# Move the three FFN weight loads from the head of the scalar queue to the start of the staged loop, behind the first edge gathers, and move the tensor engine's wait for them to the first expert layer

A Trainium2 kernel in raw Bass, reviewed for correctness before it was run.

## The reference

~~~python
import numpy as np
import jax
import jax.numpy as jnp
def _softmax(x, axis=-1):
    return jax.nn.softmax(x, axis=axis)
def _gelu(x):
    return jax.nn.gelu(x, approximate=True)
def _silu(x):
    return jax.nn.silu(x)
def _sigmoid(x):
    return jax.nn.sigmoid(x)
def _layernorm(x, axis=-1, eps=1e-05):
    m = jnp.mean(x, axis=axis, keepdims=True)
    v = jnp.var(x, axis=axis, keepdims=True)
    return (x - m) / jnp.sqrt(v + eps)
def _scatter_add(tgt, idx, src, axis=0):
    return tgt.at[idx].add(src)
def _segment_sum(src, seg, n):
    return jax.ops.segment_sum(src, seg, n)
kernel_name = 'mk_gnn_ffn_d1_gnn_r8_b69f6c'
def setup_inputs(seed: int=0):
    np.random.seed(seed)
    _w = jnp.asarray
    def _rec_inputs():
        import jax
        import jax.numpy as jnp
        _gk = jax.random.key(seed)
        x = 3.789e-05 + 1 * jax.random.normal(jax.random.fold_in(_gk, 1), (6250, 256), jnp.float32)
        _s = jax.random.randint(jax.random.fold_in(_gk, 2), (50000,), 0, 6250, jnp.int32)
        _d = jax.random.randint(jax.random.fold_in(_gk, 3), (50000,), 0, 6250, jnp.int32)
        _loop = jnp.arange(6250, dtype=jnp.int32)
        src = jnp.concatenate([_s, _d, _loop])
        dst = jnp.concatenate([_d, _s, _loop])
        _o = jnp.argsort(dst, stable=True)
        src = src[_o]
        dst = dst[_o]
        edge_attr3_1x1 = jax.random.uniform(jax.random.fold_in(_gk, 12), (106250, 1, 1), jnp.float32, 0.0, 0.999998)
        return (x, src, dst, edge_attr3_1x1)
    x, src, dst, edge_attr3_1x1 = _rec_inputs()
    def _L0_gnn_setup():
        import jax, jax.numpy as jnp
        import numpy as np
        N, F_IN, H, OUT, E = (4000, 256, 4, 64, 64000)
        NEG_SLOPE = 0.2
        key = jax.random.key(seed)
        ks = jax.random.split(key, 7)
        return {'feat': jax.random.normal(ks[0], (N, F_IN), dtype=jnp.float32), 'dist': jax.random.uniform(ks[1], (E, 1, 1), dtype=jnp.float32), 'W': jax.random.normal(ks[2], (F_IN, H * OUT), dtype=jnp.float32) * (1.0 / np.sqrt(F_IN)), 'w_att_src': jax.random.normal(ks[3], (1, H, OUT), dtype=jnp.float32) * 0.1, 'w_att_dst': jax.random.normal(ks[4], (1, H, OUT), dtype=jnp.float32) * 0.1, 'src': jax.random.randint(ks[5], (E,), 0, N, dtype=jnp.int32), 'dst': jax.random.randint(ks[6], (E,), 0, N, dtype=jnp.int32)}
    _L0_gnn_all = _L0_gnn_setup()
    _L0_gnn_in = {k: v for k, v in _L0_gnn_all.items() if k in ('W', 'w_att_src', 'w_att_dst')}
    del _L0_gnn_all
    def _L0_ffn_setup():
        import jax, jax.numpy as jnp
        import numpy as np
        BN_EPS = 0.001
        def _bn(h, g, b, m, v):
            return g * (h - m) * jax.lax.rsqrt(v + BN_EPS) + b
        key = jax.random.key(seed)
        ks = jax.random.split(key, 8)
        B, F, Df = (256, 64, 256)
        E, H, D = (8, 256, 256)
        s1 = 1.0 / np.sqrt(Df)
        s2 = 1.0 / np.sqrt(H)
        return {'x': jax.random.normal(ks[0], (B, F, Df), jnp.float32), 'Wr': jax.random.normal(ks[1], (Df, E), jnp.float32) * s1, 'br': jnp.zeros((E,), jnp.float32), 'W1': jax.random.normal(ks[2], (E, Df, H), jnp.float32) * s1, 'b1': jnp.zeros((E, H), jnp.float32), 'g1': jnp.ones((E, H), jnp.float32), 'be1': jnp.zeros((E, H), jnp.float32), 'm1': jnp.zeros((E, H), jnp.float32), 'v1': jnp.ones((E, H), jnp.float32), 'W2': jax.random.normal(ks[3], (E, H, H), jnp.float32) * s2, 'b2': jnp.zeros((E, H), jnp.float32), 'g2': jnp.ones((E, H), jnp.float32), 'be2': jnp.zeros((E, H), jnp.float32), 'm2': jnp.zeros((E, H), jnp.float32), 'v2': jnp.ones((E, H), jnp.float32), 'Wo': jax.random.normal(ks[4], (E, H, D), jnp.float32) * s2, 'bo': jnp.zeros((E, D), jnp.float32)}
    _L0_ffn_all = _L0_ffn_setup()
    _L0_ffn_in = {k: v for k, v in _L0_ffn_all.items() if k in ('Wr', 'br', 'W1', 'b1', 'g1', 'be1', 'm1', 'v1', 'W2', 'b2', 'g2', 'be2', 'm2', 'v2', 'Wo', 'bo')}
    del _L0_ffn_all
    return {'x': x, 'src': src, 'dst': dst, 'edge_attr3_1x1': edge_attr3_1x1, 'L0_gnn_W': _L0_gnn_in['W'], 'L0_gnn_w_att_src': _L0_gnn_in['w_att_src'], 'L0_gnn_w_att_dst': _L0_gnn_in['w_att_dst'], 'L0_ffn_Wr': _L0_ffn_in['Wr'], 'L0_ffn_br': _L0_ffn_in['br'], 'L0_ffn_W1': _L0_ffn_in['W1'], 'L0_ffn_b1': _L0_ffn_in['b1'], 'L0_ffn_g1': _L0_ffn_in['g1'], 'L0_ffn_be1': _L0_ffn_in['be1'], 'L0_ffn_m1': _L0_ffn_in['m1'], 'L0_ffn_v1': _L0_ffn_in['v1'], 'L0_ffn_W2': _L0_ffn_in['W2'], 'L0_ffn_b2': _L0_ffn_in['b2'], 'L0_ffn_g2': _L0_ffn_in['g2'], 'L0_ffn_be2': _L0_ffn_in['be2'], 'L0_ffn_m2': _L0_ffn_in['m2'], 'L0_ffn_v2': _L0_ffn_in['v2'], 'L0_ffn_Wo': _L0_ffn_in['Wo'], 'L0_ffn_bo': _L0_ffn_in['bo']}
def reference(x, src, dst, edge_attr3_1x1, L0_gnn_W, L0_gnn_w_att_src, L0_gnn_w_att_dst, L0_ffn_Wr, L0_ffn_br, L0_ffn_W1, L0_ffn_b1, L0_ffn_g1, L0_ffn_be1, L0_ffn_m1, L0_ffn_v1, L0_ffn_W2, L0_ffn_b2, L0_ffn_g2, L0_ffn_be2, L0_ffn_m2, L0_ffn_v2, L0_ffn_Wo, L0_ffn_bo):
    import jax
    import jax.numpy as jnp
    def _L0_gnn_ref(feat, dist, W, w_att_src, w_att_dst, src, dst):
        import jax, jax.numpy as jnp
        import numpy as np
        N, F_IN, H, OUT, E = (4000, 256, 4, 64, 64000)
        NEG_SLOPE = 0.2
        n = feat.shape[0]
        ft = (feat @ W).reshape(n, H, OUT)
        e_src = jnp.sum(ft * w_att_src, axis=-1, keepdims=True)
        e_dst = jnp.sum(ft * w_att_dst, axis=-1, keepdims=True)
        e = e_src[src] + e_dst[dst]
        e = jnp.where(e >= 0, e, NEG_SLOPE * e)
        emax = jax.ops.segment_max(e, dst, num_segments=n)
        ex = jnp.exp(e - emax[dst])
        denom = jax.ops.segment_sum(ex, dst, num_segments=n)
        a = ex / denom[dst] * dist
        m = ft[src] * a
        out = jax.ops.segment_sum(m, dst, num_segments=n)
        return out.reshape(n, H * OUT)
    def _L0_ffn_ref(x, Wr, br, W1, b1, g1, be1, m1, v1, W2, b2, g2, be2, m2, v2, Wo, bo):
        import jax, jax.numpy as jnp
        import numpy as np
        BN_EPS = 0.001
        def _bn(h, g, b, m, v):
            return g * (h - m) * jax.lax.rsqrt(v + BN_EPS) + b
        feat = jnp.mean(x, axis=0)
        w = jax.nn.softmax(feat @ Wr + br, axis=-1)
        h = jnp.einsum('bfd,edh->bfeh', x, W1) + b1
        h = jax.nn.relu(_bn(h, g1, be1, m1, v1))
        h = jnp.einsum('bfeh,ehk->bfek', h, W2) + b2
        h = jax.nn.relu(_bn(h, g2, be2, m2, v2))
        y = jnp.einsum('bfeh,ehd->bfed', h, Wo) + bo
        return jnp.einsum('bfed,fe->bfd', y, w)
    x = x + _L0_gnn_ref(_layernorm(x, axis=-1), edge_attr3_1x1, L0_gnn_W, L0_gnn_w_att_src, L0_gnn_w_att_dst, src, dst)
    x = x + _L0_ffn_ref(_layernorm(x, axis=-1)[None], L0_ffn_Wr, L0_ffn_br, L0_ffn_W1, L0_ffn_b1, L0_ffn_g1, L0_ffn_be1, L0_ffn_m1, L0_ffn_v1, L0_ffn_W2, L0_ffn_b2, L0_ffn_g2, L0_ffn_be2, L0_ffn_m2, L0_ffn_v2, L0_ffn_Wo, L0_ffn_bo)[0]
    return x
_drawn_inputs = setup_inputs
def setup_inputs(seed=0):
    import zlib
    import numpy as np
    out = dict(_drawn_inputs(seed))
    spreads = {'L0_ffn_br': (0.0, 0.1),
     'L0_ffn_b1': (0.0, 0.325),
     'L0_ffn_g1': (1.0, 0.2),
     'L0_ffn_be1': (0.0, 0.331),
     'L0_ffn_m1': (0.0, 0.322),
     'L0_ffn_v1': (1.0, 0.6),
     'L0_ffn_b2': (0.0, 0.1),
     'L0_ffn_g2': (1.0, 0.2),
     'L0_ffn_be2': (0.0, 0.1),
     'L0_ffn_m2': (0.0, 0.1),
     'L0_ffn_v2': (1.0, 0.569),
     'L0_ffn_bo': (0.0, 0.1)}
    factors = {}
    for name, (base, spread) in spreads.items():
        noise = np.random.default_rng([zlib.crc32(name.encode()), seed]).standard_normal(out[name].shape)
        drawn = base * np.exp(spread * noise) if base else spread * noise
        out[name] = jnp.asarray(drawn.astype(out[name].dtype))
    for name, factor in factors.items():
        out[name] = (out[name] * factor).astype(out[name].dtype)
    return out
~~~

## The kernel before

This version passed the check below.

Parts that the change does not touch are left out, as marked.

~~~python
from contextlib import ExitStack
import concourse.bass as bass
from concourse import mybir
ALU = mybir.AluOpType
ACT = mybir.ActivationFunctionType
AX = mybir.AxisListType
F32 = mybir.dt.float32
I32 = mybir.dt.int32
U32 = mybir.dt.uint32
F32R = mybir.dt.float32r
BF16 = mybir.dt.bfloat16
P = 128
NT = 125
D = 256
KC = D // P
H = 4
DH = D // H
ROW = D + H
ROWX = ROW + H
TE = 18
WIN = P * TE
TH = TE * H
EX = 8
SLOPE = 0.2
LN_EPS = 1e-5
BN_EPS = 1e-3
BIG = 1e37
TINY = 1e-30
RING = 2
CHUNKS = 4
TC = TE // 2
PARTS = 3
NCOL = PARTS * H + 1
YS = EX + 1
SMALL_RUN = 6
MAXIMA_STEPS = 16
SUMS_STEPS = 16
GATE_STEPS = 3
class Pair:
# ... lines 40 to 48 left out
    def par(self):
        return self.off % 2
    def begins(self, d):
        return isinstance(self.k, int) and self.off < d
    def within(self, count):
# ... lines 54 to 77 left out
class Chain:
# ... lines 79 to 85 left out
    def settle(self, alone=None):
        self.eng.wait_ge(self.sem, self.base + self.count)
        if alone is not None:
            self.eng.sem_inc(alone, 1)
def gnn_ffn_kernel(nc, x, src, dst, dist, W, att_src, att_dst, Wr, br, W1, b1, g1, be1, m1, v1, W2, b2, g2, be2,
                   m2, v2, Wo, bo, out):
    N = x.shape[0]
    E = src.shape[0]
    TILES = N // NT
    NP = TILES // 2
    EB = E // NT
    assert NP * 2 * NT == N and EB * NT == E and TILES + 1 <= P and NP >= 4
    EPAD = (-(E + WIN)) % P
    PADDED = E + WIN + EPAD
    with ExitStack() as ctx:
        def sb(name, shape, dt=F32):
            return ctx.enter_context(nc.sbuf_tensor(name, shape, dt))
        def bank(name):
            return ctx.enter_context(nc.psum_tensor(name, [P, 512], F32))
        def sem(name):
            return ctx.enter_context(nc.semaphore(name))
        table = nc.dram_tensor("table", [N, ROW], F32, kind="Internal").ap()
        src_pad = nc.dram_tensor("src_pad", [PADDED], I32, kind="Internal").ap()
        dst_pad = nc.dram_tensor("dst_pad", [PADDED + P], I32, kind="Internal").ap()
        dist_pad = nc.dram_tensor("dist_pad", [PADDED], F32, kind="Internal").ap()
# ... lines 111 to 123 left out
        neg_fill = sb("neg_fill", [P, TE], I32)
        w1 = sb("w1", [P, EX * KC, D])
        w2 = sb("w2", [P, EX * KC, D])
        wo = sb("wo", [P, EX * KC, D])
        wr = sb("wr", [P, KC, EX])
        br_row = sb("br_row", [1, EX])
# ... lines 130 to 188 left out
        attn_in, small_in, pads_src = sem("attn_in"), sem("small_in"), sem("pads_src")
        weights_in = sem("weights_in")
        consts = sem("consts")
        dve_step = sem("dve_step")
# ... lines 193 to 203 left out
        setup_done = sem("setup_done")
        passed = sem("passed")
        win_in = [sem("win_in0"), sem("win_in1")]
        x_in = [sem("x_in0"), sem("x_in1")]
        dst_row_in = sem("dst_row_in")
        rows_in = [sem("rows_in0"), sem("rows_in1")]
        esrc_kept = sem("esrc_kept")
        ends_ready, onehot_kept = sem("ends_ready"), sem("onehot_kept")
# ... lines 212 to 225 left out
        table2 = nc.dram_tensor("table2", [N, ROW], F32, kind="Internal").ap()
        CH = -(-E // P)
# ... lines 228 to 251 left out
        MAX_STEPS, SUM_STEPS, TILE_STEPS = 3, 5, 5
# ... lines 253 to 260 left out
        XALL = RING * 2 * TE * ROW - (NP - 2) * 2 * D
# ... lines 262 to 275 left out
        J = TILES + 1
# ... lines 277 to 284 left out
        PER_WIN = 16 * 6
        PER_ROWS = 16 * 2 * TE
        @block.sync
        def _(sp):
# ... lines 289 to 291 left out
            def load_x(g):
                if g.begins(2):
                    target = x_first[0:NT, g.par, :, :]
                else:
                    sp.wait_ge(t_x[g.par], g.half * 16)
                    sp.sem_inc(passed, 1)
                    target = x_all[0:NT, bass.ds((g.n - 2) * 2 * D, 2 * D)].rearrange("p (u d) -> p u d", u=2)
                sp.dma_start(target, x_pairs[g.n]).then_inc(t_x[g.par], 16)
# ... lines 300 to 304 left out
            def store_rows(g):
                sp.wait_ge(t_kept, g.n * 2 + 2)
                sp.sem_inc(passed, 1)
                sp.dma_start(table_pairs[g.n], ft_rows[0:NT, g.par, :, :]).then_inc(t_stored[g.par], 16)
            def load_and_store(g):
# ... lines 310 to 317 left out
            def path():
                sp.sem_inc(res_free, 1)
                with sp.Fori(0, TILES) as j:
                    sp.wait_ge(res_ready, j + 1)
                    sp.dma_start(table2[bass.ds(j * NT, NT), :], gp_res[0:NT, :]).then_inc(res_stored, 16)
                    sp.wait_ge(res_stored, j * 16 + 16)
                    sp.sem_inc(res_free, 1)
                sp.wait_ge(sum_free, TILES * CH + 1)
                sp.dma_start(table.rearrange("(a b) c -> a (b c)", a=NT), table2.rearrange("(a b) c -> a (b c)", a=NT)).then_inc(gp_tables, 16)
# ... lines 327 to 334 left out
            def load_windows(g):
                for u in range(2):
                    first = sp.value_load(plan_i[0:1, bass.ds(g.n * 2 + u, 1)], min_val=0, max_val=E)
                    for buf, dram, off in ((src_win, src_pad.bitcast(U32), 0), (dst_win, dst_pad, 1), (dist_win, dist_pad, 0)):
                        sp.dma_start(buf[:, g.par, u, :], dram[bass.ds(first + off, WIN)].rearrange("(p t) -> p t", t=TE)).then_inc(win_in[g.par], 16)
            def load_res(g):
                sp.dma_start(x_res[0:NT, g.par, :, :], x_pairs[g.n]).then_inc(x_in[g.par], 16)
            def load_dst_row(g, c):
                if not g.begins(1) or c:
                    sp.wait_ge(onehotT_ready, g.n * 4 + c)
                    sp.sem_inc(passed, 1)
                first = sp.value_load(plan_i[0:1, bass.ds(g.n * 2 + c // 2, 1)], min_val=0, max_val=E)
                sp.dma_start(dst_row[:], dst_pad[bass.ds(first + 1 + (c % 2) * (WIN // 2), WIN // 2)].rearrange("(a t) -> a t", a=1).broadcast_to([P, WIN // 2])
                             ).then_inc(dst_row_in, 16)
            def store(f):
                sp.wait_ge(y_added, f.n * YS + YS)
                sp.sem_inc(passed, 1)
                sp.dma_start(out_pairs[f.n], x1[0:NT, f.par, :, :]).then_inc(out_stored[f.par], 16)
            load_windows(Pair(0, 0))
# ... lines 354 to 357 left out
            def body(f, g, a):
                reload = g is not None and (g + 2).within(NP)
                if reload:
                    sp.wait_ge(msg_ready, g.n * CHUNKS + 1)
                    sp.sem_inc(passed, 1)
                    load_windows(g + 2)
                if f is not None and not f.begins(1):
                    store(f + -1)
                if a is not None:
                    for c in range(1, 4):
                        load_dst_row(a, c)
                if reload:
                    sp.wait_ge(xn_ready, g.n * 2 + 2)
                    sp.sem_inc(passed, 1)
                    load_res(g + 2)
                if a is not None and (a + 1).within(NP):
# ... lines 374 to 379 left out
        def _(pool):
# ... lines 381 to 407 left out
            def path():
                pool.wait_ge(table_ready, 1)
                pool.sem_inc(tile_go, 1)
                with pool.Fori(0, TILES) as j:
                    with pool.Fori(0, CH) as i:
# ... lines 413 to 415 left out
                        pool.wait_ge(max_in, i * 32 + 32)
                        pool.sem_inc(passed, 1)
                        pool.indirect_dma_start(gp_rows, None, table, bass.IndirectOffsetOnAxis(gp_src[:, 0:1], 0)).then_inc(max_rows, 16)
                    pool.wait_ge(max_free, j * CH + CH + 1)
                    pool.sem_inc(passed, 1)
                    with pool.Fori(0, CH) as i:
                        pool.wait_ge(sum_free, j * CH + i + 1)
# ... lines 423 to 426 left out
                        pool.wait_ge(sum_in, i * 64 + 64)
                        pool.sem_inc(passed, 1)
                        pool.indirect_dma_start(gp_rows, None, table, bass.IndirectOffsetOnAxis(gp_src[:, 0:1], 0)).then_inc(sum_rows, 16)
                    pool.wait_ge(sum_free, j * CH + CH + 1)
                    pool.sem_inc(passed, 1)
                    pool.inc_swdge_sem([max_in, max_rows, sum_in, sum_rows], [32 * CH, 16 * CH, 64 * CH, 16 * CH], mode="sub")
                    pool.nop().then_inc(tile_go, 1)
            general(pool, path)
            pool.wait_ge(setup_done, 1)
            def gather(g):
                pool.wait_ge(win_in[g.par], (g.half + 1) * PER_WIN)
                pool.sem_inc(passed, 1)
                for u in range(2):
                    if not g.begins(2):
                        pool.wait_ge(lo_ready, g.n * CHUNKS - 6 + 2 * u)
                        pool.sem_inc(passed, 1)
                    for t in range(TE):
                        pool.indirect_dma_start(gath[:, g.par, u, t, :], None, table,
                                                bass.IndirectOffsetOnAxis(src_win[:, g.par, u, t:t + 1], 0)
                                                ).then_inc(rows_in[g.par], 16)
            over_pairs(pool, 0, NP, gather, peel=2)
        @block.tensor
        def _(pe):
# ... lines 450 to 454 left out
            def turn_x(g):
                pe.wait_ge(t_norm, g.n * 2 + 2)
                if not g.begins(1):
                    pe.wait_ge(t_xT, g.n)
                for u in range(2):
# ... lines 460 to 463 left out
            def project(g):
                pe.wait_ge(t_xT, g.n + 1)
                if not g.begins(1):
                    pe.wait_ge(t_rows, g.n * 2)
                for u in range(2):
# ... lines 469 to 498 left out
                mm.then_inc(back_done, 1)
            def to_nodes(g):
                pe.wait_ge(ends_ready, g.n + 1)
                for u in range(2):
                    pe.wait_ge(onehot_ready, g.n * 2 + u + 1)
                    for t in range(TE):
                        col = (u * TE + t) * NCOL
                        mm = pe.matmul(bankC[0:NT, col:col + NCOL], onehot_b[:, u, t, :], ends[:, u, t, :],
                                       start=True, stop=True)
                        if u * TE + t == 2 * TE - 1:
                            mm.then_inc(nodes_done, 1)
                        yield
            def to_edges(g):
                pe.wait_ge(onehotT_ready, g.n * 4 + 4)
                pe.wait_ge(edm_ready, g.n + 1)
                for u in range(2):
                    for t in range(TE):
                        col = (u * TE + t) * 2 * H
                        for part in range(PARTS):
                            mm = pe.matmul(bankB[:, col:col + 2 * H], onehot_t[0:NT, u, t:WIN:TE], edm_parts[0:NT, part, u, :],
                                           start=(part == 0), stop=(part == PARTS - 1))
                        if u * TE + t == 2 * TE - 1:
                            mm.then_inc(edge_done, 1)
                        yield
            def aggregate(g, c):
                pe.wait_ge(onehot_kept, g.n * CHUNKS + c + 1)
                pe.wait_ge(lo_ready, g.n * CHUNKS + c + 1)
                u, cols = c // 2, (c % 2) * TC
                for t in range(TC):
                    pe.matmul(bankE[u][0:NT, 0:ROW], onehot[:, t, :], msg_hi[:, t, :],
                              start=(cols + t == 0), stop=False)
                    mm = pe.matmul(bankE[u][0:NT, 0:ROW], onehot[:, t, :], msg_lo[:, t, :],
                                   start=False, stop=(cols + t == TE - 1))
                mm.then_inc(agg_done, 1)
            def turn_x1(g):
                pe.wait_ge(xn_ready, g.n * 2 + 2)
                for u in range(2):
                    for c in range(KC):
                        mm = pe.transpose(bankA[:, (c * 2 + u) * NT:(c * 2 + u + 1) * NT],
                                          xn[0:NT, u, c * P:(c + 1) * P], ident[0:NT, 0:NT])
                mm.then_inc(xT_done, 1)
            def route(g):
                pe.wait_ge(xT_ready, g.n + 1)
                for u in range(2):
                    o = bankE[1][0:NT, u * EX:(u + 1) * EX]
                    for c in range(KC):
                        pe.matmul(o, xT[:, g.par, c, u, :], wr[:, c, :], start=(c == 0), stop=False)
                    mm = pe.matmul(o, ones[0:1, 0:NT], br_row[0:1, :], start=False, stop=True)
                mm.then_inc(route_done, 1)
            def turn_gate(f):
                pe.wait_ge(gate_ready, f.n + 1)
                for u in range(2):
                    mm = pe.transpose(bankC[0:EX, u * NT:(u + 1) * NT], gate[0:NT, f.par, u, :], ident[0:NT, 0:NT])
                mm.then_inc(gateT_done, 1)
            def out_bias(f):
                pe.wait_ge(gateT_kept, f.n + 1)
                if not f.begins(1):
                    pe.wait_ge(y_added, f.n * YS)
                for u in range(2):
                    mm = pe.matmul(bankY[0:NT, u * D:(u + 1) * D], gate_t[:, u, :], bo_rows[:, :], start=True, stop=True)
                mm.then_inc(y_done, 1)
            def layer(weights, e, operand, target, between):
                for hc in range(KC):
                    for c in range(KC):
                        mm = pe.matmul(target[:, hc * 2 * NT:(hc + 1) * 2 * NT],
                                       weights[:, e * KC + c, hc * P:(hc + 1) * P], operand(c),
                                       start=(c == 0), stop=(c == KC - 1))
                        if hc * KC + c < KC * KC - 1:
                            between()
                return mm
            def layer1(f, e, between):
                if e or not f.begins(1):
                    pe.wait_ge(h1_kept, f.n * EX + e)
                if e == 0:
                    pe.wait_ge(xT_ready, f.n + 1)
                layer(w1, e, lambda c: xT[:, f.par, c, :, :].rearrange("p u n -> p (u n)"), bankH1, between).then_inc(h1_done, 1)
            def layer2(f, e, between):
                pe.wait_ge(h1_kept, f.n * EX + e + 1)
                if e or not f.begins(1):
                    pe.wait_ge(h2_kept, f.n * EX + e)
                layer(w2, e, lambda c: h1[:, c, :, :].rearrange("p u n -> p (u n)"), bankH2, between).then_inc(h2_done, 1)
            def layer3(f, e, between):
                pe.wait_ge(h2_kept, f.n * EX + e + 1)
                pe.wait_ge(y_added, f.n * YS + e + 1)
                for u in range(2):
                    for c in range(KC):
                        mm = pe.matmul(bankY[0:NT, u * D:(u + 1) * D], h2[:, c, u, :], wo[:, e * KC + c, :],
                                       start=(c == 0), stop=(c == KC - 1))
                        if u * KC + c < 2 * KC - 1:
                            between()
                mm.then_inc(y_done, 1)
            def nothing():
                pass
            def body(f, g, a):
                for s in range(EX):
                    small = to_nodes(a) if a is not None and s == 7 else to_edges(g) if g is not None and s == 0 else iter(())
                    def between():
                        for _ in range(SMALL_RUN):
                            next(small, None)
                    if f is not None:
                        layer1(f, s, between if s == 7 else nothing)
                        if s == 0:
                            route(f)
                        if s == 1:
                            turn_gate(f)
                        if s == 2:
                            out_bias(f)
                    if a is not None:
                        if s == 2:
                            turn_logits(a)
                        if s == 4:
                            turn_back(a)
                    if f is not None and (s >= 1 or not f.begins(1)):
                        layer2(*before(f, s, 1), between)
                    if g is not None and s == 7:
                        turn_x1(g)
                    if f is not None and (s >= 2 or not f.begins(1)):
                        layer3(*before(f, s, 2), between)
                    for _ in small:
                        pass
                    if g is not None and 2 <= s < 2 + CHUNKS:
                        aggregate(g, s - 2)
            def path():
                with pe.Fori(0, TILES) as j:
                    pe.wait_ge(tile_go, j + 1)
                    pe.sem_inc(passed, 1)
                    with pe.Fori(0, CH) as i:
                        pe.wait_ge(max_rows, i * 16 + 16)
                        for h in range(H):
                            mm = pe.matmul(bankA[0:NT, h * P:(h + 1) * P], gp_rows[:, D + h:D + h + 1].broadcast_to([P, NT]),
                                           ident[:, :], start=True, stop=True)
                        mm.then_inc(max_spread, 1)
                    with pe.Fori(0, CH) as i:
                        pe.wait_ge(sum_masks, j * CH + i + 1)
                        pe.matmul(bankB[:, 0:2 * H], gp_onehot_t[0:NT, :], gp_edm[0:NT, :], start=True, stop=True).then_inc(sum_edge, 1)
                        pe.wait_ge(sum_msg, j * CH + i + 1)
                        pe.matmul(bankE[0][0:NT, 0:ROW], gp_onehot[:, :], gp_rows[:, :], start=True, stop=True).then_inc(sum_agg, 1)
            general(pe, path)
            pe.wait_ge(weights_in, 16 * 3)
            over_stages(pe, NP, body)
            last = Pair(0, NP - 1)
            layer2(last, EX - 1, nothing)
            layer3(last, EX - 2, nothing)
            layer3(last, EX - 1, nothing)
        @block.scalar
        def _(act):
            act.dma_start(wr[:], Wr.rearrange("(c k) e -> k c e", k=P)).then_inc(small_in, 16)
            act.dma_start(br_row[:], br.rearrange("(a e) -> a e", a=1)).then_inc(small_in, 16)
            act.dma_start(bo_rows[:], bo).then_inc(small_in, 16)
            for l, params in enumerate(((b1, g1, be1, m1, v1), (b2, g2, be2, m2, v2))):
                for i, prm in enumerate(params):
                    act.dma_start(bn_rows[16 * i:16 * i + 16, l, :], prm.rearrange("e (c k) -> (e c) k", k=P)).then_inc(small_in, 16)
            for buf, dram in ((w1, W1), (w2, W2), (wo, Wo)):
                act.dma_start(buf[:], dram.rearrange("e (c k) n -> k (e c) n", k=P)).then_inc(weights_in, 16)
            act.wait_ge(consts, 3)
            def root(g):
                act.wait_ge(t_var, g.n + 1)
                act.activation(t_root[0:NT, g.par, :], t_mv[0:NT, g.par, :, 1], ACT.Sqrt, bias=eps_ln[0:NT, :]).then_inc(t_std, 1)
            def keep_xT(g):
                act.wait_ge(t_turned, g.n + 1)
                if not g.begins(2):
                    act.wait_ge(t_ft, g.n * 2 - 2)
                act.activation(xT[:, g.par, :, :, :].rearrange("p c u n -> p u c n"),
                               bankA[:, 0:2 * KC * NT].rearrange("p (u c n) -> p u c n", u=2, c=KC),
                               ACT.Copy).then_inc(t_xT, 1)
            def keep_rows(g):
                act.wait_ge(t_ft, g.n * 2 + 2)
                if not g.begins(2):
                    act.wait_ge(t_stored[g.par], g.half * 16)
                for u in range(2):
                    act.activation(ft_rows[0:NT, g.par, u, :], bankE[u][0:NT, 0:ROW], ACT.Copy).then_inc(t_kept, 1)
                    act.activation(edst[0:NT, bass.ds(g.n * 2 + u, 1), :].rearrange("p a h -> p (a h)"),
                                   bankE[u][0:NT, ROW:ROWX], ACT.Copy).then_inc(t_rows, 1)
            root(Pair(0, 0))
            root(Pair(0, 1))
            keep_xT(Pair(0, 0))
            def turn(g):
                root(g)
                keep_xT(g + -1)
                keep_rows(g + -2)
            over_pairs(act, 2, NP, turn, peel=2)
            keep_xT(Pair(0, NP - 1))
            keep_rows(Pair(0, NP - 2))
            keep_rows(Pair(0, NP - 1))
            act.wait_ge(bn_sum, 1)
            act.activation(bn_cols[:, :, 4, :], bn_cols[:, :, 4, :], ACT.Sqrt).then_inc(bn_root, 1)
            def keep_esrc(g):
                act.wait_ge(rows_in[g.par], (g.half + 1) * PER_ROWS)
                act.activation(esrc[:].rearrange("p u (t h) -> p (u t) h", h=H),
                               gath[:, g.par, :, :, D:ROW].rearrange("p u t h -> p (u t) h"), ACT.Copy).then_inc(esrc_kept, 1)
            def keep_turned(g):
                act.wait_ge(turn_done, g.n + 1)
                act.activation(turned[:].rearrange("r u k e -> r (u k e)"), bankA[0:TH, 0:4 * P], ACT.Copy).then_inc(turn_kept, 1)
            def keep_onehot(g, c):
                act.wait_ge(onehot_ready, g.n * 2 + c // 2 + 1)
                if c or not g.begins(1):
                    act.wait_ge(agg_done, g.n * CHUNKS + c)
                cols = (c % 2) * TC
                act.activation(onehot[:], onehot_b[:, c // 2, cols:cols + TC, :], ACT.Copy).then_inc(onehot_kept, 1)
            def keep_high(g, c):
                act.wait_ge(msg_ready, g.n * CHUNKS + c + 1)
                if c or not g.begins(1):
                    act.wait_ge(agg_done, g.n * CHUNKS + c)
                cols = (c % 2) * TC
                act.activation(msg_hi[:], gath[:, g.par, c // 2, cols:cols + TC, :], ACT.Copy).then_inc(hi_ready, 1)
            def exp_logits(g):
                act.wait_ge(logit_ready, g.n + 1)
                act.activation(gath[:, g.par, :, :, D:ROW].rearrange("p u t h -> p (u t) h"), lz[:, :, :], ACT.Exp).then_inc(ex_ready, 1)
            def root1(g, u):
                act.wait_ge(var_ready, g.n * 2 + u + 1)
                act.activation(std[0:NT, u:u + 1], mv[0:NT, u, 1:2], ACT.Sqrt, bias=eps_ln[0:NT, :]).then_inc(std_ready, 1)
            def keep_x1T(g):
                act.wait_ge(xT_done, g.n + 1)
                act.activation(xT[:, g.par, :, :, :].rearrange("p c u n -> p (c u n)"), bankA[:, 0:2 * KC * NT], ACT.Copy).then_inc(xT_ready, 1)
            def exp_route(f):
                act.wait_ge(rsub_ready, f.n + 1)
                act.activation(rexp[0:NT, :, :], rsub[0:NT, :, :], ACT.Exp).then_inc(rexp_ready, 1)
            def keep_gate(f):
                act.wait_ge(gateT_done, f.n + 1)
                act.activation(gate_t[:].rearrange("e u n -> e (u n)"), bankC[0:EX, 0:2 * NT], ACT.Copy).then_inc(gateT_kept, 1)
            def relu(f, e, l, done, target, source):
                act.wait_ge(done, f.n * EX + e + 1)
                kept = h1_kept if l == 0 else h2_kept
                for hc in range(KC):
                    ins = act.activation(target[:, hc, :, :].rearrange("p u n -> p (u n)"),
                                         source[:, hc * 2 * NT:(hc + 1) * 2 * NT], ACT.Relu,
                                         bias=bn_shift[:, l, e * KC + hc:e * KC + hc + 1],
                                         scale=bn_scale[:, l, e * KC + hc:e * KC + hc + 1])
                ins.then_inc(kept, 1)
            def relu1(f, e):
                if e or not f.begins(1):
                    act.wait_ge(h2_done, f.n * EX + e)
                relu(f, e, 0, h1_done, h1, bankH1)
            def relu2(f, e):
                if e or not f.begins(1):
                    act.wait_ge(y_done, f.n * YS + e + (1 if e else 0))
                relu(f, e, 1, h2_done, h2, bankH2)
            def body(f, g, a):
                for s in range(EX):
                    if g is not None and s == 6:
                        root1(g, 0)
                    if g is not None and s == 1:
                        exp_logits(g)
                    if f is not None:
                        if s == 0:
                            exp_route(f)
                        relu1(f, s)
                        if s == 1:
                            keep_gate(f)
                    if a is not None and s == 2:
                        keep_turned(a)
                    if g is not None and s == 7:
                        keep_x1T(g)
                    if f is not None and (s >= 1 or not f.begins(1)):
                        relu2(*before(f, s, 1))
                    if a is not None and s == 1:
                        keep_esrc(a)
                    if g is not None:
                        if 1 <= s < 1 + CHUNKS:
                            keep_high(g, s - 1)
                        if 2 <= s < 1 + CHUNKS:
                            keep_onehot(g, s - 1)
                        if s == 6:
                            root1(g, 1)
                    if a is not None and s == 7:
                        keep_onehot(a, 0)
            def path():
                with act.Fori(0, TILES) as j:
                    with act.Fori(0, CH) as i:
                        act.wait_ge(sum_logit, j * CH + i + 1)
                        act.activation(gp_rows[:, D:ROW], gp_l, ACT.Exp).then_inc(sum_ex, 1)
            general(act, path)
            act.wait_ge(bn_ready, 1)
            over_stages(act, NP, body)
            relu2(Pair(0, NP - 1), EX - 1)
        @block.vector
        def _(dve):
            own = Chain(dve, dve_step)
            dve.wait_ge(consts, 9)
            own.did(dve.tensor_copy(iota[:], iota_i[:]))
            own.did(dve.tensor_copy(base[:], base_i[:]))
            own.did(dve.tensor_copy(node[:], node_i[:]))
            own.did(dve.tensor_copy(bound[:], bound_i[:]))
            own.did(dve.memset(change[:], 1.0))
            dve.wait_ge(attn_in, 48)
            for c in range(KC):
                for k in range(2):
                    own.did(dve.tensor_tensor(att_prod, wx[:, c, 0:D], att[:, k, :], ALU.mult))
                    own.settle()
                    ins = dve.tensor_reduce(wx[:, c, D + k * H:D + (k + 1) * H],
                                            att_prod.rearrange("p (h c) -> p h c", h=H), AX.X, ALU.add)
                    if c == KC - 1 and k == 1:
                        ins.then_inc(wx_ready, 1)
                    else:
                        own.did(ins)
                        own.settle()
            fixed = own.count
            def x_of(g, u):
                if g.begins(2):
                    return x_first[0:NT, g.par, u, :]
                return x_all[0:NT, bass.ds((g.n - 2) * 2 * D + u * D, D)]
            def moments(g):
                if not g.begins(1):
                    dve.wait_ge(t_var, g.n)
                dve.wait_ge(t_x[g.par], (g.half + 1) * 16)
                for u in range(2):
                    ins = dve.bn_stats(stats[0:NT, u, :], x_of(g, u))
                own.did(ins)
                own.settle(alone=passed)
                for u in range(2):
                    ins = dve.bn_aggr(t_mv[0:NT, g.par, u, :], stats[0:NT, u, :])
                ins.then_inc(t_var, 1)
            def norm(g):
                dve.wait_ge(t_std, g.n + 1)
                own.did(dve.reciprocal(t_root[0:NT, g.par, :], t_root[0:NT, g.par, :]))
                own.settle()
                if not g.begins(2):
                    dve.wait_ge(t_turned, g.n - 1)
                for u in range(2):
                    dve.tensor_scalar(xnt[0:NT, g.par, u, :], x_of(g, u), t_mv[0:NT, g.par, u, 0:1],
                                      t_root[0:NT, g.par, u:u + 1], ALU.subtract, ALU.mult).then_inc(t_norm, 1)
            def normalise(g):
                own.start(fixed + g.n * 2 - 1)
                moments(g)
                norm(g + -1)
            own.start(fixed)
            moments(Pair(0, 0))
            normalise(Pair(0, 1))
            dve.wait_ge(p_all, 16)
            dve.tensor_copy(first_dst[0:NT, :], dst_all[0:NT, 0:1].broadcast_to([NT, J])).then_inc(p_first, 1)
            own.start(fixed + 3)
            dve.wait_ge(p_coarse, 1)
            own.did(dve.tensor_scalar(scr[0:J, 0:NT], bankH1[0:J, 0:NT], bound[0:J, :], None, ALU.is_lt, ALU.add,
                                      accum_out=coarse[0:J, :]))
            own.settle()
            own.did(dve.tensor_scalar(blkf[0:J, :], coarse[0:J, :], -1.0, 0.0, ALU.add, ALU.max))
            own.settle()
            dve.tensor_copy(blk_i[0:J, :], blkf[0:J, :]).then_inc(p_block, 1)
            fixed += own.count
            over_pairs(dve, 2, NP, normalise, peel=1)
            own.start(fixed + 2 * NP - 1)
            norm(Pair(0, NP - 1))
            own.start(fixed + 2 * NP)
            dve.wait_ge(p_fetched, 16)
            own.did(dve.tensor_scalar(scr[0:J, :], blk[0:J, :], bound[0:J, :], None, ALU.is_lt))
            own.settle()
            own.did(dve.tensor_reduce(fine[0:J, :], scr[0:J, :], AX.X, ALU.add))
            dve.wait_ge(p_in, 16)
            own.did(dve.tensor_tensor(scr2[0:NT, :], dst_prev[0:NT, :], dst_all[0:NT, :], ALU.is_gt))
# ... lines 848 to 884 left out
            def path():
                mine = Chain(dve, gp_dve)
                dve.sem_inc(max_free, 1)
                dve.sem_inc(sum_free, 1)
                with dve.Fori(0, TILES) as j:
                    dve.wait_ge(tile_go, j + 1)
# ... lines 891 to 894 left out
                    mine.did(dve.memset(gp_nmax[0:NT], -BIG))
                    mine.settle(alone=passed)
                    with dve.Fori(0, CH) as i:
                        mine.start(tile_base + i * MAX_STEPS + 1)
# ... lines 899 to 914 left out
                    mine.did(dve.scalar_tensor_tensor(gp_edm[0:NT, H:2 * H], gp_zmax[0:NT], SLOPE, gp_zmax[0:NT], ALU.mult, ALU.max))
                    mine.settle(alone=passed)
                    with dve.Fori(0, CH) as i:
                        mine.start(tile_base + CH * MAX_STEPS + 3 + i * SUM_STEPS)
# ... lines 919 to 984 left out
            def make_onehot(g, u):
                dve.wait_ge(rel_ready, g.n + 1)
                if not g.begins(1):
                    dve.wait_ge(onehot_kept, g.n * CHUNKS - 2 + 2 * u)
                dve.tensor_tensor(onehot_b[:, u, :, :], iota[:].unsqueeze(1).broadcast_to([P, TE, NT]),
# ... lines 990 to 1040 left out
            def residual(g, u):
# ... lines 1042 to 1046 left out
                own.settle()
                if not g.begins(2):
                    dve.wait_ge(out_stored[g.par], g.half * 16)
                own.did(dve.tensor_tensor(x1[0:NT, g.par, u, :].rearrange("n (h c) -> n h c", h=H),
# ... lines 1051 to 1055 left out
                own.did(dve.bn_stats(stats[0:NT, u, :], x1[0:NT, g.par, u, :]))
                own.settle(alone=passed)
                dve.bn_aggr(mv[0:NT, u, :], stats[0:NT, u, :]).then_inc(var_ready, 1)
            def norm1(g, u):
# ... lines 1060 to 1093 left out
            def body(f, g, a):
# ... lines 1095 to 1099 left out
                for s in range(EX):
# ... lines 1101 to 1133 left out
                    if a is not None and s == 7:
                        make_onehot_t(a, 3)
                        node_maxima(a)
                    if f is not None and (s >= 2 or not f.begins(1)):
                        pair, expert = before(f, s, 2)
                        add_y(pair, expert + 1)
# ... lines 1140 to 1144 left out
INS = ["x", "src", "dst", "edge_attr3_1x1", "L0_gnn_W", "L0_gnn_w_att_src", "L0_gnn_w_att_dst", "L0_ffn_Wr", "L0_ffn_br",
       "L0_ffn_W1", "L0_ffn_b1", "L0_ffn_g1", "L0_ffn_be1", "L0_ffn_m1", "L0_ffn_v1", "L0_ffn_W2", "L0_ffn_b2",
       "L0_ffn_g2", "L0_ffn_be2", "L0_ffn_m2", "L0_ffn_v2", "L0_ffn_Wo", "L0_ffn_bo"]
def kernel(**inputs):
# ... lines 1149 to 1153 left out
    for name in INS:
        a = np.ascontiguousarray(inputs[name])
        arrays[f"in_{name}"] = a
        args.append(nc.dram_tensor(f"in_{name}", a.shape, mybir.dt.from_np(a.dtype), kind="ExternalInput").ap())
    out = nc.dram_tensor("out", arrays["in_x"].shape, F32, kind="ExternalOutput").ap()
# ... lines 1159 to 1161 left out
~~~

## The change

The three large weight loads (w1, w2, wo) used to be issued at the start and shared the DMA engines with the setup traffic. This version issues them from the scalar engine after setup, once the first edge-row gather has landed. The tensor engine no longer waits for the weights before the staged loop. It waits just before the first expert layer of the first pair, so the attention stages of the first pairs overlap the loads.

~~~diff
--- before.py
+++ after.py
@@ -570,8 +570,10 @@
                 if e or not f.begins(1):
                     pe.wait_ge(h1_kept, f.n * EX + e)
                 if e == 0:
                     pe.wait_ge(xT_ready, f.n + 1)
+                    if f.begins(1):
+                        pe.wait_ge(weights_in, 16 * 3)
                 layer(w1, e, lambda c: xT[:, f.par, c, :, :].rearrange("p u n -> p (u n)"), bankH1, between).then_inc(h1_done, 1)
             def layer2(f, e, between):
                 pe.wait_ge(h1_kept, f.n * EX + e + 1)
                 if e or not f.begins(1):
@@ -633,9 +635,8 @@
                         pe.matmul(bankB[:, 0:2 * H], gp_onehot_t[0:NT, :], gp_edm[0:NT, :], start=True, stop=True).then_inc(sum_edge, 1)
                         pe.wait_ge(sum_msg, j * CH + i + 1)
                         pe.matmul(bankE[0][0:NT, 0:ROW], gp_onehot[:, :], gp_rows[:, :], start=True, stop=True).then_inc(sum_agg, 1)
             general(pe, path)
-            pe.wait_ge(weights_in, 16 * 3)
             over_stages(pe, NP, body)
             last = Pair(0, NP - 1)
             layer2(last, EX - 1, nothing)
             layer3(last, EX - 2, nothing)
@@ -647,10 +648,8 @@
             act.dma_start(bo_rows[:], bo).then_inc(small_in, 16)
             for l, params in enumerate(((b1, g1, be1, m1, v1), (b2, g2, be2, m2, v2))):
                 for i, prm in enumerate(params):
                     act.dma_start(bn_rows[16 * i:16 * i + 16, l, :], prm.rearrange("e (c k) -> (e c) k", k=P)).then_inc(small_in, 16)
-            for buf, dram in ((w1, W1), (w2, W2), (wo, Wo)):
-                act.dma_start(buf[:], dram.rearrange("e (c k) n -> k (e c) n", k=P)).then_inc(weights_in, 16)
             act.wait_ge(consts, 3)
             def root(g):
                 act.wait_ge(t_var, g.n + 1)
                 act.activation(t_root[0:NT, g.par, :], t_mv[0:NT, g.par, :, 1], ACT.Sqrt, bias=eps_ln[0:NT, :]).then_inc(t_std, 1)
@@ -768,8 +767,12 @@
                         act.wait_ge(sum_logit, j * CH + i + 1)
                         act.activation(gp_rows[:, D:ROW], gp_l, ACT.Exp).then_inc(sum_ex, 1)
             general(act, path)
             act.wait_ge(bn_ready, 1)
+            act.wait_ge(rows_in[0], 16)
+            act.sem_inc(passed, 1)
+            for buf, dram in ((w1, W1), (w2, W2), (wo, Wo)):
+                act.dma_start(buf[:], dram.rearrange("e (c k) n -> k (e c) n", k=P)).then_inc(weights_in, 16)
             over_stages(act, NP, body)
             relu2(Pair(0, NP - 1), EX - 1)
         @block.vector
         def _(dve):
~~~

## The check

The check is the build for the chip, then a run in the instruction-level simulator with its race detector on. The run must end, and the outputs must be finite and agree with the reference within bounds. The ways it can end:

A. it passes
B. a data race: two accesses to the same memory (SBUF, PSUM or DRAM) that nothing orders, a PSUM bank conflict among them
C. a semaphore race: a wait that different increments can meet, or an increment or clear that is not ordered with a wait and can change what the wait sees
D. deadlock or hang: instructions wait on each other for ever, whether the build finds the cycle, the simulator stops, or the run times out
E. NaN or inf turns up in an output or on the way
F. wrong values: finite, but they differ from the reference by more than the check allows
G. a read of memory that was never written or still holds another tile's data, or an access out of bounds
H. the build refuses the kernel: no space, an operand or instruction that the hardware rules do not allow, or a check of the builder such as low-precision accumulation
I. the chip stops the program with an error

## The review, before the run

**Weights, data ordering.** The only writers of `w1`, `w2` and `wo` are the three DMAs, each with `.then_inc(weights_in, 16)`. The reader shown is PE, in `layer1`, `layer2` and `layer3`. The first use in PE order is `layer1(f, 0)` of the first pair, now behind `pe.wait_ge(weights_in, 16 * 3)`. The value 48 needs all three loads, so it also covers `w2` and `wo`, which PE reads later in program order. PE work before that point (`turn_logits`, `turn_back`, `to_nodes`, `to_edges`, `aggregate`, `turn_x1`) uses none of the three. `route` runs after `layer1(f, 0)` and uses `wr` and `br_row`, which are on `small_in` and were not moved. Safe.

**Does the guarded wait get emitted?** `f.begins(1)` needs an integer `k` and `off < 1`. The same test already decides whether the first pair skips `layer2` and the `h1_kept` wait, so pair 0 must be peeled in `over_stages`. The wait is emitted once, before any expert matmul. Safe.

**Buffer reuse.** The old version wrote the weight buffers at the very start with no wait, and they kept their contents through setup and the general path. Writing them later clobbers nothing that the old version kept there.

**Deadlock.** ACT now stops at `act.wait_ge(rows_in[0], 16)` before the stages. Pool's first gather needs `setup_done` and `win_in[0]`; its `lo_ready` wait is skipped for pairs 0 and 1. In the first stage only `a` exists, and ACT's first action there is `keep_esrc(a)` at s == 1, which waits for `rows_in[0]` to reach PER_ROWS = 16·2·18 = 576. ACT would therefore stop on the same semaphore anyway. The weight DMAs depend on nothing in FFN, and PE's wait comes two stages later. No cycle.

**`passed`.** It is incremented by several engines and no line shown waits on it. One more increment is harmless.

**The new wait on `rows_in[0]`.** This place deserves the least trust. `gather` issues, for pair 0, 2·18 = 36 indirect DMAs, all with `.then_inc(rows_in[g.par], 16)` and with no wait between them inside a block of 18. All 36 can be in flight together. A threshold of 16 is 1 of 36 shares.

Nothing orders the first DMA's completion before the second's. The Trainium skill's DMA page says that DMAs sharing a semaphore can fill each other's counts, since each of 16 engines posts its own +1, and that queue order is not completion order. The value 16 can be met by gather 0, by gather 5, or by a mixture. That is a wait which different increments can meet.

ACT uses no gathered row because of this wait; it is only a timing gate. The result is therefore right whichever DMA meets it, but a checker of semaphore determinism judges the wait, not its purpose.

The rest of the kernel avoids this pattern. `keep_esrc` waits for the full `(g.half + 1) * PER_ROWS`, and window loads are awaited at the full PER_WIN. `load_x` holds each later load with `sp.wait_ge(t_x[g.par], g.half * 16)`, although successive loads into `x_all` go to disjoint columns. The evident reason is that two loads on one `t_x` semaphore must not be outstanding together. Partial thresholds such as `consts >= 3` appear to count ordered engine increments, not DMAs.

What could save it is a detector that treats DMAs of one Pool queue as completing in order. Then 16 would mean gather 0. The `t_x` guard is for loads on one queue too, which argues against that.

**Numerics, shapes, build.** The DMA expressions are unchanged, no arithmetic changes, and no allocation is added. Three more transfers beside the gathers change timing only.

Chances: A 0.25, B 0.03, C 0.66, D 0.03, E 0.005, F 0.005, G 0.01, H 0.005, I 0.005.

Forecast: C

## The result

The version failed with a semaphore race.

~~~text
SemaphoreRace: Activation (I-4243) waits for semaphore $140 rows_in0 >= 16, which can be met by Pool (I-1198) (incremented it to 16) and also by Pool (I-1240) (incremented it to 240): on hardware the wait may pass after either.
~~~

## The repair

A later version passed the same check. Against the failing version:

~~~diff
--- before.py
+++ after.py
@@ -762,19 +762,19 @@
                     if a is not None and s == 7:
                         keep_onehot(a, 0)
             def path():
                 with act.Fori(0, TILES) as j:
                     with act.Fori(0, CH) as i:
                         act.wait_ge(sum_logit, j * CH + i + 1)
                         act.activation(gp_rows[:, D:ROW], gp_l, ACT.Exp).then_inc(sum_ex, 1)
             general(act, path)
             act.wait_ge(bn_ready, 1)
-            act.wait_ge(rows_in[0], 16)
+            act.wait_ge(win_in[1], PER_WIN)
             act.sem_inc(passed, 1)
             for buf, dram in ((w1, W1), (w2, W2), (wo, Wo)):
                 act.dma_start(buf[:], dram.rearrange("e (c k) n -> k (e c) n", k=P)).then_inc(weights_in, 16)
             over_stages(act, NP, body)
             relu2(Pair(0, NP - 1), EX - 1)
         @block.vector
         def _(dve):
             own = Chain(dve, dve_step)
             dve.wait_ge(consts, 9)
~~~

## Why

The fault is `act.wait_ge(rows_in[0], 16)`, added ahead of the moved weight loads. The semaphore it waits on is raised in `gather` by `pool.indirect_dma_start(...).then_inc(rows_in[g.par], 16)`, once per gathered column. For pair 0 that is 2 · TE = 36 DMAs, which raise `rows_in[0]` to PER_ROWS = 16 · 2 · 18 = 576.

Nothing holds these DMAs apart. The only wait inside the loop over `u` is on `lo_ready`, and `if not g.begins(2)` skips it for the first two pairs. Once `win_in[0]` reaches its count, Pool issues all 36 without waiting for any of them to complete.

A threshold of 16 therefore asks for one DMA's worth out of 36 that may be in flight together. The tool names two of the increments that can meet it. One took the count to 16. The other took it to 240, which at 16 per increment is the fifteenth.

In the order the simulator ran, the first brought the count to the threshold. Nothing orders the fifteenth after the first, so on hardware the wait may pass after either. The message names only those two, and the evidence does not settle why the checker chose the fifteenth rather than the second or the last.

`keep_esrc` waits on the same semaphore and does not have this defect. Its value, `(g.half + 1) * PER_ROWS`, is 576 for pair 0, the sum of all 36 increments. No single DMA can stand in for another when every one is needed.

The repair changes one line: the gate becomes `act.wait_ge(win_in[1], PER_WIN)`. PER_WIN is 16 · 6 = 96. `load_windows` issues six DMAs for a pair, three buffers for each of two values of `u`, each adding 16. The wait needs all six of one pair's loads, so there is no choice among them.

In the lines shown, the next pair of that parity, pair 3, is loaded from `body`, after `sp.wait_ge(msg_ready, g.n * CHUNKS + 1)` with `g` at pair 1, which is `msg_ready >= 5`. The lines that raise `msg_ready` are left out. Pair 1's messages appear to need the exponentials that ACT computes in `exp_logits`, which comes after this wait in ACT's program. The passing run agrees that no later load can supply the count.

This cures the race: the new wait has one meaning. It also moves the gate. The weight loads now follow the arrival of pair 1's windows, not the first landed gather. Whether they start earlier or later than was intended is not shown.

The rest of the change stays in the passing version, so it is not at fault. That covers the three weight DMAs in their new place on the scalar queue, `act.sem_inc(passed, 1)`, and PE's `weights_in` wait inside `layer1` under `f.begins(1)`.

Waiting for `rows_in[0]` at PER_ROWS would also need every increment, as `keep_esrc` does, and would delay the loads until all of pair 0's rows had landed (not run).

## On a chip

The wait could pass at a different moment from run to run: the Trainium skill's DMA page says that DMAs in flight on one semaphore can fill each other's counts. By the code shown, that would shift only when the weight loads start: `keep_esrc` waits for the full count before it reads gathered rows, and PE waits for `weights_in` at 48 before it reads the weights. No wrong value is expected, though nothing shown was run on a chip.

## The review in hindsight

The review chose C and named the line. The deciding step was to count the increments behind the threshold: "A threshold of 16 is 1 of 36 shares", after establishing that the 36 gathers carry no wait between them for the first pairs.

It then kept two questions apart. It found that the result would be right whichever DMA met the wait, and did not let that close the suspicion: "a checker of semaphore determinism judges the wait, not its purpose". The tool's message, with counts 16 and 240, is that case.

It also tested the one way out, completion in queue order, against the `t_x` guard in `load_x`, which keeps two loads on one semaphore from being outstanding together. It left the chance of passing at 0.25. The weights ordering and the `begins(1)` guard, which it closed, are unchanged in the passing version, and nothing shown contradicts its deadlock argument, which concerned the wait that the repair replaced. No real flaw stands out.

## What to carry to other kernels

When a wait is added on a semaphore that several DMAs raise, count how many of them can be in flight together and compare the threshold with the count once all of them have landed. A threshold above the count before them and below that final count can be met by different DMAs, and the race detector refused one here although the wait was only a timing gate and no data depended on it. Gate on a full count, such as all six increments of one pair's window loads, and check that no further DMA on that semaphore can be issued before the wait has passed, unless its issuer is ordered after all the increments that the wait counts, as SP is in `load_x` by its own wait.
